# Finer interleaving of shifted-score tiles, guest transposes and value products in the attention pipeline

A Trainium2 kernel in raw Bass, reviewed for correctness before it was run.

## The reference

~~~python
import numpy as np
import jax
import jax.numpy as jnp
def _softmax(x, axis=-1):
    return jax.nn.softmax(x, axis=axis)
def _gelu(x):
    return jax.nn.gelu(x, approximate=True)
def _silu(x):
    return jax.nn.silu(x)
def _sigmoid(x):
    return jax.nn.sigmoid(x)
def _layernorm(x, axis=-1, eps=1e-05):
    m = jnp.mean(x, axis=axis, keepdims=True)
    v = jnp.var(x, axis=axis, keepdims=True)
    return (x - m) / jnp.sqrt(v + eps)
def _scatter_add(tgt, idx, src, axis=0):
    return tgt.at[idx].add(src)
def _segment_sum(src, seg, n):
    return jax.ops.segment_sum(src, seg, n)
kernel_name = 'mk_xattn_ffn_d1_seqx_r4_1576ee'
def setup_inputs(seed: int=0):
    np.random.seed(seed)
    _w = jnp.asarray
    def _rec_inputs():
        import jax
        import jax.numpy as jnp
        _rk = jax.random.key(seed)
        x = 7.22e-05 + 1 * jax.random.normal(jax.random.fold_in(_rk, 1), (32, 128, 512), jnp.float32)
        _lenS = 128 - jax.random.randint(jax.random.fold_in(_rk, 7), (32,), 0, max(1, 128 // 4) + 1, jnp.int32)
        _lenS2 = 128 - jax.random.randint(jax.random.fold_in(_rk, 8), (32,), 0, max(1, 128 // 4) + 1, jnp.int32)
        _ctx_2048P = jax.random.normal(jax.random.fold_in(_rk, 11), (32, 16, 512), jnp.float32)
        _ctx_2048c = jax.random.dirichlet(jax.random.fold_in(_rk, 511), 0.3 * jnp.ones((16,), jnp.float32), (32, 128))
        _ctx_2048t = jnp.einsum('bsk,bkd->bsd', _ctx_2048c, _ctx_2048P)
        _ctx_2048t = _ctx_2048t * jax.lax.rsqrt(jnp.mean(jnp.square(_ctx_2048t)) + 1e-12) * 0.953939
        ctx_2048 = 4.13588e-05 + 0.999923 * (_ctx_2048t + 0.3 * jax.random.normal(jax.random.fold_in(_rk, 611), (32, 128, 512), jnp.float32))
        return (x, ctx_2048)
    x, ctx_2048 = _rec_inputs()
    def _L0_xattn_setup():
        import jax, jax.numpy as jnp
        import numpy as np
        N_HEAD = 8
        key = jax.random.key(seed)
        k1, k2, k3 = jax.random.split(key, 3)
        b, d, m = (4, 256, 512)
        c, n = (256, 512)
        q = jax.random.normal(k1, (b, d, m), dtype=jnp.float32)
        k = jax.random.normal(k2, (d // d * b, d, n), dtype=jnp.float32).reshape(b, d, n)
        v = jax.random.normal(k3, (b, c, n), dtype=jnp.float32)
        return {'q': q, 'k': k, 'v': v}
    _L0_xattn_all = _L0_xattn_setup()
    _L0_xattn_in = {k: v for k, v in _L0_xattn_all.items() if k in ()}
    del _L0_xattn_all
    def _L0_ffn_setup():
        import jax, jax.numpy as jnp
        import numpy as np
        DIM = 512
        HIDDEN = 2048
        NUM_EXPERTS = 2
        BATCH, SEQ = (4, 256)
        key = jax.random.key(seed)
        k1, k2, k3, k4 = jax.random.split(key, 4)
        x = jax.random.normal(k1, (BATCH, SEQ, DIM), dtype=jnp.float32)
        w_router = jax.random.normal(k2, (NUM_EXPERTS, DIM), dtype=jnp.float32) * (1.0 / np.sqrt(DIM))
        w_fc = jax.random.normal(k3, (NUM_EXPERTS, HIDDEN, DIM), dtype=jnp.float32) * (1.0 / np.sqrt(DIM))
        w_proj = jax.random.normal(k4, (NUM_EXPERTS, DIM, HIDDEN), dtype=jnp.float32) * (1.0 / np.sqrt(HIDDEN))
        return {'x': x, 'w_router': w_router, 'w_fc': w_fc, 'w_proj': w_proj}
    _L0_ffn_all = _L0_ffn_setup()
    _L0_ffn_in = {k: v for k, v in _L0_ffn_all.items() if k in ('w_router', 'w_fc', 'w_proj')}
    del _L0_ffn_all
    return {'x': x, 'ctx_2048': ctx_2048, 'L0_ffn_w_router': _L0_ffn_in['w_router'], 'L0_ffn_w_fc': _L0_ffn_in['w_fc'], 'L0_ffn_w_proj': _L0_ffn_in['w_proj']}
def reference(x, ctx_2048, L0_ffn_w_router, L0_ffn_w_fc, L0_ffn_w_proj):
    import jax
    import jax.numpy as jnp
    def _L0_xattn_ref(q, k, v):
        import jax, jax.numpy as jnp
        import numpy as np
        N_HEAD = 8
        b, d, m = q.shape
        c = v.shape[1]
        h = N_HEAD
        qh = q.reshape(b * h, d // h, m)
        kh = k.reshape(b * h, d // h, -1)
        vh = v.reshape(b * h, c // h, -1)
        scale = 1.0 / jnp.sqrt(jnp.asarray(d // h, dtype=q.dtype))
        qk = jnp.einsum('bdm,bdn->bmn', qh, kh) * scale
        sm = jax.nn.softmax(qk, axis=-1)
        ret = jnp.einsum('bmn,bcn->bcm', sm, vh)
        return ret.reshape(b, c, m)
    def _L0_ffn_ref(x, w_router, w_fc, w_proj):
        import jax, jax.numpy as jnp
        import numpy as np
        DIM = 512
        HIDDEN = 2048
        NUM_EXPERTS = 2
        BATCH, SEQ = (4, 256)
        bsz, seq, dim = x.shape
        num_experts = w_router.shape[0]
        x_flat = x.reshape(-1, dim)
        logits = x_flat @ w_router.T
        probs = jax.nn.softmax(logits, axis=-1)
        top_idx = jnp.argmax(probs, axis=-1)
        top_weight = jnp.take_along_axis(probs, top_idx[:, None], axis=1)[:, 0]
        h = jnp.einsum('nd,ehd->enh', x_flat, w_fc)
        a = jnp.square(jnp.where(h >= 0, h, 0.5 * h))
        expert_out = jnp.einsum('enh,edh->end', a, w_proj)
        mask = (top_idx[None, :] == jnp.arange(num_experts)[:, None]).astype(x.dtype)
        out = jnp.einsum('end,en->nd', expert_out, mask * top_weight[None, :])
        return out.reshape(bsz, seq, dim)
    x = x + _L0_xattn_ref(_layernorm(x, axis=-1), ctx_2048, ctx_2048)
    x = x + _L0_ffn_ref(_layernorm(x, axis=-1), L0_ffn_w_router, L0_ffn_w_fc, L0_ffn_w_proj)
    return x
_drawn_inputs = setup_inputs
def setup_inputs(seed=0):
    import zlib
    import numpy as np
    out = dict(_drawn_inputs(seed))
    spreads = {}
    factors = {}
    for name, (base, spread) in spreads.items():
        noise = np.random.default_rng([zlib.crc32(name.encode()), seed]).standard_normal(out[name].shape)
        drawn = base * np.exp(spread * noise) if base else spread * noise
        out[name] = jnp.asarray(drawn.astype(out[name].dtype))
    for name, factor in factors.items():
        out[name] = (out[name] * factor).astype(out[name].dtype)
    return out
~~~

## The kernel before

This version passed the check below.

Parts that the change does not touch are left out, as marked.

~~~python
from contextlib import ExitStack
import concourse.bass as bass
from concourse import mybir
ALU = mybir.AluOpType
ACT = mybir.ActivationFunctionType
AX = mybir.AxisListType
F32 = mybir.dt.float32
BF16 = mybir.dt.bfloat16
I32 = mybir.dt.int32
F32R = mybir.dt.float32r
P = 128
def wait(eng, sem, value):
    if not isinstance(value, int) or value > 0:
        eng.wait_ge(sem, value)
def build_program(nc, x, ctx, w_router, w_fc, w_proj, out):
    NB, D, M = x.shape
    H = 8
    DH = D // H
    NCH = M // P
    GH = 4
    NG = H // GH
    NQ = NG * NCH
    NE, HID, _ = w_fc.shape
    NTOK = NB * D
    CAP = NTOK + P
    NT = CAP // P
    KC = M // P
    HH = HID // 2
    HS = HH // 512
    HC = HH // P
    HI, LO = 0, 1
    ROW = M + 4
    LEAD = 4
    SPLIT = 6
    KR = SPLIT * DH
    EPS = 1e-5
    SCALE = 1.0 / float(DH) ** 0.5
    RING = 3
    K_PART = [0, 1, 0, 1, 2, 0]
    Q_PART = [0, 0, 1, 1, 0, 2]
    assert D == P and M == 512 and NQ == H and NB == NE * HID // P
    sorted_rows = nc.dram_tensor("sorted_rows", (CAP, ROW), F32, kind="Internal").ap()
    partial = nc.dram_tensor("partial", (CAP, M), F32, kind="Internal").ap()
    up_t = nc.dram_tensor("up_t", (2, P, NE, 2, KC, HH), F32, kind="Internal").ap()
    down_t = nc.dram_tensor("down_t", (2, P, NE, 2, HC, M), F32, kind="Internal").ap()
# ... lines 46 to 49 left out
    def wfc_block(n):
        return wfc_rows[(n // 8) % 2 * (HID // P) + n // 16 * HC + n % 8]
    def wpr_block(n):
        return wpr_rows[n // 4, :, bass.ds((n % 4) * 512, 512)]
    with ExitStack() as outer:
        def sem(name):
            return outer.enter_context(nc.semaphore(name))
        def psum(name, shape):
            return outer.enter_context(nc.psum_tensor(name, shape, F32))
        def keep(name, shape, dt):
            return outer.enter_context(nc.sbuf_tensor(name, shape, dt))
        s_pair = [psum("s_pair0", [P, 2, 512]), psum("s_pair1", [P, 2, 512])]
        st_bank = [psum("st_bank0", [P, 512]), psum("st_bank1", [P, 512])]
        o_bank, m_bank = psum("o_bank", [P, 512]), psum("m_bank", [P, 512])
        ident = keep("ident", [P, P], F32)
# ... lines 65 to 70 left out
        def sb(name, shape, dt):
            return inner.enter_context(nc.sbuf_tensor(name, shape, dt))
        kst = sb("kst", [P, RING, H, M], BF16)
        qst = sb("qst", [P, RING, H, M], BF16)
        probs = sb("probs", [P, 4, GH, M], F32)
        x_in = sb("x_in", [P, M], F32)
        c_in = sb("c_in", [P, M], F32)
        x_res = sb("x_res", [P, M], F32)
        kparts = sb("kparts", [P, 3, M], BF16)
        qparts = sb("qparts", [P, 3, M], BF16)
        krest = sb("krest", [P, M], F32)
        qrest = sb("qrest", [P, M], F32)
        qf = sb("qf", [P, M], F32)
# ... lines 84 to 90 left out
        o_norm = sb("o_norm", [P, NCH, D], F32)
        rsum = sb("rsum", [P, NCH, GH], F32)
        row = sb("row", [P, ROW], F32)
        weighted = sb("weighted", [P, M], F32)
# ... lines 95 to 108 left out
        neg_b = sb("neg_b", [P, 1], F32)
        ranks = sb("ranks", [P, 2], F32)
        slot = sb("slot", [P, 1], I32)
        pad_row = sb("pad_row", [P, ROW], F32)
# ... lines 113 to 122 left out
        def sb2(name, shape, dt):
            return second.enter_context(nc.sbuf_tensor(name, shape, dt))
# ... lines 125 to 140 left out
        h_bank = [s_pair[0][:, 0, :], s_pair[1][:, 0, :]]
        at_bank, y_bank, xt_bank = st_bank, o_bank, m_bank
        x_loaded, c_loaded, res_loaded = sem("x_loaded"), sem("c_loaded"), sem("res_loaded")
        wr_loaded = sem("wr_loaded")
        wst_loaded = [sem("wst_loaded0"), sem("wst_loaded1")]
        const_a, const_ready = sem("const_a"), sem("const_ready")
        v_const = sem("v_const")
        wdiff_ready = sem("wdiff_ready")
        k1_done, krest_done, k2_done, k3_done = (sem(n) for n in ("k1_done", "krest_done", "k2_done", "k3_done"))
        q1_done, qrest_done, q2_done, q3_done = (sem(n) for n in ("q1_done", "qrest_done", "q2_done", "q3_done"))
        stats1_done, mv1_done, ve1_done, rstd1_done, q_done = (
            sem(n) for n in ("stats1_done", "mv1_done", "ve1_done", "rstd1_done", "q_done"))
        k_stacked, q_stacked = sem("k_stacked"), sem("q_stacked")
        scored, maxed, head_copied = sem("scored"), sem("maxed"), sem("head_copied")
        max_t, c1_done, crest_done, c2_done, c_stacked = (
            sem(n) for n in ("max_t", "c1_done", "crest_done", "c2_done", "c_stacked"))
        shifted, exped, pv_done = sem("shifted"), sem("exped"), sem("pv_done")
        v_t, v_half = sem("v_t"), [sem("v_half0"), sem("v_half1")]
        o_moved = [sem("o_moved0"), sem("o_moved1")]
# ... lines 160 to 163 left out
        stats2_done, mv2_done, ve2_done, rstd2_done = (
            sem(n) for n in ("stats2_done", "mv2_done", "ve2_done", "rstd2_done"))
        ldiff_done, one_done, ranked, nega_done, negb_done = (
            sem(n) for n in ("ldiff_done", "one_done", "ranked", "nega_done", "negb_done"))
        slot_done, count_done, token_done, row_done, scattered = (
            sem(n) for n in ("slot_done", "count_done", "token_done", "row_done", "scattered"))
        guest_read = sem("guest_read")
        pad_a, pad_done, table_a, table_done, padded = (
            sem(n) for n in ("pad_a", "pad_done", "table_a", "table_done", "padded"))
# ... lines 173 to 188 left out
        def has(b):
            return not isinstance(b, int) or 0 <= b < NB
        def iterations(eng, emit):
            for it in range(-3, 2):
# ... lines 193 to 205 left out
        def score_head(it, s):
            return (it + 1, s + LEAD) if s < H - LEAD else (it + 2, s + LEAD - H)
        def guests(it, s):
            counts = [it + (s > 1), it + (s > 3), it + 3 + (s > 5), it - 1 + (s > 6)]
            if isinstance(it, int):
                return sum(min(max(n, 0), NB) for n in counts)
            return it * 4 + (2 + (s > 1) + (s > 3) + (s > 5) + (s > 6))
        def settled(eng):
            eng.sem_inc(passed, 1)
        block = outer.enter_context(nc.Block())
        @block.sync
        def _(sp):
            sp.dma_start(weighted[:, :], w_router[0].partition_broadcast(P)).then_inc(wr_loaded, 16)
            sp.dma_start(wdiff[:, :], w_router[1].partition_broadcast(P)).then_inc(wr_loaded, 16)
            def load_inputs(b):
                wait(sp, krest_done, b)
                wait(sp, k1_done, b)
                wait(sp, v_t, b)
                sp.dma_start(c_in[:, :], ctx_dh[b]).then_inc(c_loaded, 16)
                wait(sp, q_done, b)
                sp.dma_start(x_in[:, :], x_dh[b]).then_inc(x_loaded, 16)
# ... lines 227 to 229 left out
            def step(it):
                if has(it + 2):
                    b = it + 2
                    wait(sp, shifted, (b - RING + 1) * NQ * GH)
                    settled(sp)
                    wait(sp, k3_done, b + 1)
                    for n, part in enumerate(K_PART):
                        if part == 0:
                            wait(sp, k1_done, b + 1)
                        if part == 1:
                            wait(sp, k2_done, b + 1)
                        sp.dma_start(kst[n * DH:(n + 1) * DH, b % RING, :, :],
                                     kparts[:, part, :]).then_inc(k_stacked, 16)
                if has(it - 1):
                    wait(sp, mid_done, it - 1)
# ... lines 245 to 265 left out
            def store_weights(it, w):
                if w == 0:
                    def dst(part):
                        return up_t[it // 16, :, (it // 8) % 2, part, :, bass.ds(it % 8 * P, P)]
                else:
                    def dst(part):
                        return down_t[(it % 4) // 2, :, it // 16, part, bass.ds((it % 2) * 4, 4),
                                      bass.ds((it // 4) % 4 * P, P)]
                sp.wait_ge(w_split[w], it + 1)
# ... lines 275 to 296 left out
            def load_rows(n):
                if not isinstance(n, int) or n >= 3:
                    sp.wait_ge(y_done, n - 2)
                    settled(sp)
                wait(sp, rows_loaded, 16 * n)
                if not isinstance(n, int):
                    settled(sp)
                sp.dma_start(rows_in[:, n % 3, :],
# ... lines 305 to 309 left out
            def load_part(n):
                sp.wait_ge(part_loaded, 16 * (n - NT)) if not isinstance(n, int) or n > NT else None
                if not isinstance(n, int):
                    settled(sp)
                sp.dma_start(part_in[:, n % 3, :],
# ... lines 315 to 331 left out
            with sp.Fori(NT + 2, 2 * NT) as n:
                load_rows(n)
                load_part(n)
        @block.gpsimd
        def _(pool):
            pool.memset(ident[:, :], 0.0).then_inc(const_a, 1)
            pool.memset(upper[:, :], 1.0).then_inc(const_a, 1)
            pool.memset(ones[:, :], 1.0).then_inc(const_ready, 1)
            pool.memset(neghalf[:, :], -0.5).then_inc(const_ready, 1)
            pool.wait_ge(const_a, 2)
            pool.affine_select(out=ident[:, :], in_=ident[:, :], compare_op=ALU.not_equal, fill=1.0, base=0,
                               pattern=[[-1, P]], channel_multiplier=1).then_inc(const_ready, 1)
            pool.affine_select(out=upper[:, :], in_=upper[:, :], compare_op=ALU.is_gt, fill=0.0, base=0,
                               pattern=[[1, P]], channel_multiplier=-1).then_inc(const_ready, 1)
            pool.iota(ident_i[:, :], pattern=[[0, 1]], base=0, channel_multiplier=1).then_inc(const_ready, 1)
            pool.iota(starts_i[:, :], pattern=[[P, NT]], base=0, channel_multiplier=0).then_inc(const_ready, 1)
            pool.wait_ge(const_ready, 6)
            def power(dst, var, tmp, have, mid, done, b):
                pool.wait_ge(have, b + 1)
                settled(pool)
                pool.tensor_scalar(tmp[:, :], var, EPS, None, ALU.add).then_inc(mid, 1)
                pool.wait_ge(mid, b + 1)
                pool.tensor_tensor(dst, tmp[:, :], neghalf[:, :], ALU.pow).then_inc(done, 1)
            def values(b, g):
                wait(pool, pv_done, NQ * (b - 1) + NCH * (g + 1))
                pool.wait_ge(guest_read, guests(b - 3, 6))
                pool.tensor_copy(vt[:, g * GH:(g + 1) * GH, :, 0:DH],
                                 vt_next[:, b % RING, g * GH:(g + 1) * GH, :, :]).then_inc(v_half[g], 1)
            def split_weights(it, w):
                pool.wait_ge(w_rounded[w], it + 1)
                wait(pool, w_stored[w], 32 * it)
                pool.tensor_tensor(w_lo[w][:, :, :], w_raw[w][:, :, :], w_hi[w][:, :, :].bitcast(F32),
                                   ALU.subtract).then_inc(w_split[w], 1)
            def step(it):
                b = it + 3
                if has(it):
                    values(it, 1)
                if has(b):
                    pool.wait_ge(k1_done, b + 1)
                    wait(pool, k2_done, b)
                    pool.tensor_tensor(krest[:, :], c_in[:, :], kparts[:, 0, :], ALU.subtract).then_inc(krest_done, 1)
                    power(rstd1[:, :], mv1[:, 1:2], ve1, mv1_done, ve1_done, rstd1_done, b)
                if has(it - 1):
                    power(row[:, M + 1:M + 2], row[:, M + 1:M + 2], ve2, mv2_done, ve2_done, rstd2_done, it - 1)
                if has(it):
                    split_weights(it, 0)
                if has(b):
                    pool.wait_ge(k2_done, b + 1)
                    pool.wait_ge(krest_done, b + 1)
                    pool.tensor_tensor(kparts[:, 2, :], krest[:, :], kparts[:, 1, :], ALU.subtract).then_inc(k3_done, 1)
                if has(it + 1):
                    values(it + 1, 0)
                if has(it):
                    split_weights(it, 1)
                if has(b):
                    pool.wait_ge(q1_done, b + 1)
                    wait(pool, q2_done, b)
                    pool.tensor_tensor(qrest[:, :], qf[:, :], qparts[:, 0, :], ALU.subtract).then_inc(qrest_done, 1)
                    pool.wait_ge(q2_done, b + 1)
                    pool.wait_ge(qrest_done, b + 1)
                    pool.tensor_tensor(qparts[:, 2, :], qrest[:, :], qparts[:, 1, :], ALU.subtract).then_inc(q3_done, 1)
                if has(it - 1):
                    pool.wait_ge(slot_done, it)
                    pool.wait_ge(row_done, it)
                    settled(pool)
                    pool.indirect_dma_start(
                        out=sorted_rows[:, :], out_offset=bass.IndirectOffsetOnAxis(ap=slot[:, 0:1], axis=0),
                        in_=row[:, :], in_offset=None).then_inc(scattered, 16)
            iterations(pool, step)
            pool.wait_ge(pad_done, 1)
            pool.indirect_dma_start(
                out=sorted_rows[:, :], out_offset=bass.IndirectOffsetOnAxis(ap=pad_slot[:, 0:1], axis=0),
                in_=pad_row[:, :], in_offset=None).then_inc(padded, 16)
            with pool.Fori(NT, 2 * NT) as n:
                pool.wait_ge(y_done, n + 1)
                settled(pool)
                pool.indirect_dma_start(
                    out=out[:, :], out_offset=bass.IndirectOffsetOnAxis(ap=y_token[:, 0:1], axis=0),
                    in_=y_out[:, :], in_offset=None, bounds_check=NTOK - 1, oob_is_err=False).then_inc(y_stored, 16)
            pool.wait_ge(y_stored, 16 * NT)
        @block.scalar
        def _(sc):
            def exps(b, q):
                for hh in range(GH):
                    n = (b * NQ + q) * GH + hh
                    sc.wait_ge(shifted, n + 1)
                    if hh == 0:
                        wait(sc, pv_done, b * NQ + q - 3)
                    nc.scalar.activation(probs[:, q % 4, hh, :], st_bank[hh % 2][:, :], ACT.Exp,
                                         scale=SCALE).then_inc(exped, 1)
            def step(it):
                b = it + 3
                for s in range(NQ):
                    if s == 0 and has(it - 1):
                        o_evac(it - 1, 1)
                    if s == 4 and has(it):
                        o_evac(it, 0)
                    if s < NQ - 1 and has(it):
                        exps(it, s + 1)
                    if s == NQ - 1 and has(it + 1):
                        exps(it + 1, 0)
                    if s == 1 and has(it):
                        take_weights(it, 0)
                    if s == 2 and has(b):
                        sc.wait_ge(c_loaded, 16 * (b + 1))
                        wait(sc, k_stacked, 16 * SPLIT * b)
                        nc.scalar.activation(kparts[:, 0, :], c_in[:, :], ACT.Copy).then_inc(k1_done, 1)
                    if s == 3 and has(it):
                        take_weights(it, 1)
                    if (s == 2 or s == 4) and has(it):
                        round_weights(it, (s - 2) // 2)
                    if s == 4 and has(b):
                        sc.wait_ge(krest_done, b + 1)
                        nc.scalar.activation(kparts[:, 1, :], krest[:, :], ACT.Copy).then_inc(k2_done, 1)
                    if s == 5 and has(b):
                        sc.wait_ge(v_t, b + 1)
                        wait(sc, v_half[1], b - RING + 1)
                        nc.scalar.activation(
                            vt_next[:, b % RING, :, :, :].rearrange("p h c d -> p c h d"),
                            st_bank[0][:, :].rearrange("p (c d h) -> p c h d", c=NCH, h=H),
                            ACT.Copy).then_inc(guest_read, 1)
                    if s == 5 and has(b):
                        sc.wait_ge(q_done, b + 1)
                        wait(sc, q_stacked, 16 * SPLIT * b)
                        nc.scalar.activation(qparts[:, 0, :], qf[:, :], ACT.Copy).then_inc(q1_done, 1)
                    if s == 6 and has(it - 1):
                        sc.wait_ge(ranked, it)
                        wait(sc, count_done, it - 1)
                        nc.scalar.activation(ranks[:, :], st_bank[0][:, 0:2], ACT.Copy).then_inc(guest_read, 1)
                    if s == 7 and has(b):
                        sc.wait_ge(qrest_done, b + 1)
                        nc.scalar.activation(qparts[:, 1, :], qrest[:, :], ACT.Copy).then_inc(q2_done, 1)
            def take_weights(it, w):
                sc.wait_ge(w_t[w], it + 1)
                wait(sc, w_split[w], it)
                nc.scalar.activation(w_raw[w][:, :, :], st_bank[0][:, :].rearrange("p (k n) -> p k n", k=NCH),
                                     ACT.Copy).then_inc(guest_read, 1)
            def round_weights(it, w):
                sc.wait_ge(guest_read, guests(it, 2 + 2 * w))
                wait(sc, w_stored[w], 32 * it)
                nc.scalar.activation(w_hi[w][:, :, :], w_raw[w][:, :, :], ACT.Copy).then_inc(w_rounded[w], 1)
            def o_evac(b, g):
                sc.wait_ge(pv_done, NQ * b + NCH * (g + 1))
                wait(sc, o_t[g], b)
                nc.scalar.activation(o_sb[:, g, :], o_bank[:, :], ACT.Copy).then_inc(o_moved[g], 1)
            iterations(sc, step)
            nc.scalar.activation(left_mark[:, :], neghalf[:, :], ACT.Copy).then_inc(scalar_left, 1)
            sc.wait_ge(vector_left, 1)
            def round_rows(n):
                sc.wait_ge(f_t, n + 1)
                wait(sc, h_done, HS * n)
                nc.scalar.activation(f_lnt[:, HI, :, :], xt_bank[:, :].rearrange("p (k n) -> p k n", k=KC),
                                     ACT.Copy).then_inc(f_hi_done, 1)
            def tile(n, more=True):
                sc.wait_ge(absd_done, n + 1)
                wait(sc, den_done, n)
                nc.scalar.activation(expd[:, :], absd[:, :], ACT.Exp, scale=-1.0).then_inc(expd_done, 1)
                def turned(hs):
                    m = n * HS + hs
                    sc.wait_ge(a_t, m + 1)
                    wait(sc, y_psum, m - 1)
                    nc.scalar.activation(act_t[:, HI, 4 * hs:4 * hs + 4, :],
                                         at_bank[hs % 2][:, :].rearrange("p (k n) -> p k n", k=4),
                                         ACT.Copy).then_inc(a_hi_done, 1)
                def slice_(hs):
                    m = n * HS + hs
                    sc.wait_ge(h_done, m + 1)
                    nc.scalar.activation(half_h[:, hs % 2, :], h_bank[hs % 2], ACT.Copy,
                                         scale=0.5).then_inc(half_done, 1)
                    sc.wait_ge(leaky_done, m + 1)
                    wait(sc, a_t, m - 1)
                    nc.scalar.activation(act[:, hs % 2, :], leaky[:, hs % 2, :], ACT.Square).then_inc(act_done, 1)
                slice_(0)
                turned(0)
                slice_(1)
                if more:
                    round_rows(n + 1)
                turned(1)
            round_rows(0)
            tiles(sc, tile)
        @block.tensor
        def _(pe):
            pe.wait_ge(const_ready, 6)
            pe.wait_ge(v_const, 2)
            def transposed(b, src, dst, done):
                for k in range(NCH):
                    last = nc.tensor.transpose(dst[:, k * P:(k + 1) * P], src[:, k * P:(k + 1) * P], ident[:, :])
                last.then_inc(done, 1)
            def score(b, h, j):
                n = (b * H + h) * 2 + j // 2
                if h == 0 and j == 0:
                    pe.wait_ge(k_stacked, 16 * SPLIT * (b + 1))
                    pe.wait_ge(q_stacked, 16 * SPLIT * (b + 1))
                if j % 2 == 0:
                    wait(pe, maxed, n - 1)
                last = nc.tensor.matmul(s_pair[j // 2][:, j % 2, :], qst[0:KR, b % RING, h, j * P:(j + 1) * P],
                                        kst[0:KR, b % RING, h, :], start=True, stop=True)
                if j % 2 == 1:
                    last.then_inc(scored, 1)
            def shift(it, s, b, q, hh):
                n = (b * NQ + q) * GH + hh
                h, c = (q // NCH) * GH + hh, q % NCH
                if q == 0 and hh == 0:
                    pe.wait_ge(c_stacked, 32 * (b + 1))
                wait(pe, exped, n - 1)
                if hh == 0:
                    wait(pe, guest_read, guests(it, s))
                nc.tensor.matmul(st_bank[hh % 2][:, :], kst[0:KR + 2, b % RING, h, c * P:(c + 1) * P],
                                 qst[0:KR + 2, b % RING, h, :], start=True, stop=True).then_inc(shifted, 1)
            def product(b, q):
                g, c = q // NCH, q % NCH
                pe.wait_ge(exped, (b * NQ + q + 1) * GH)
                if c == 0:
                    pe.wait_ge(v_half[g], b + 1)
                    if g == 0:
                        wait(pe, o_moved[1], b)
                    else:
                        pe.wait_ge(o_moved[0], b + 1)
                for hh in range(GH):
                    last = nc.tensor.matmul(o_bank[32 * hh:32 * hh + 32, :], vt[:, g * GH + hh, c, :],
                                            probs[:, q % 4, hh, :], start=(c == 0), stop=(c == NCH - 1))
                last.then_inc(pv_done, 1)
            def guest(it, s):
                if (s == 1 or s == 3) and has(it):
                    w = s // 2
                    pe.wait_ge(wst_loaded[w], 16 * (it + 1))
                    bank_clear(it, s)
                    transposed(it, wst[w], st_bank[0], w_t[w])
                if s == 5 and has(it + 3):
                    pe.wait_ge(c_loaded, 16 * (it + 4))
                    bank_clear(it, s)
                    transposed(it + 3, c_in, st_bank[0], v_t)
                if s == 6 and has(it - 1):
                    pe.wait_ge(one_done, it)
                    bank_clear(it, s)
                    nc.tensor.matmul(st_bank[0][:, 0:1], upper[:, :], to_one[:, :], start=True, stop=True)
                    nc.tensor.matmul(st_bank[0][:, 1:2], ones[:, :], to_one[:, :], start=True,
                                     stop=True).then_inc(ranked, 1)
            def bank_clear(it, s):
                n = (it * NQ + s + 1) * GH
                wait(pe, exped, made_tiles(n + 3))
                wait(pe, guest_read, guests(it, s))
            def made_tiles(n):
                return min(n, NB * NQ * GH) if isinstance(n, int) else n
            def made(n):
                return min(n, NB) if isinstance(n, int) else n
            def step(it):
                for s in range(NQ):
                    sb_, sh = score_head(it, s)
                    tb, tq = (it, s + 1) if s < NQ - 1 else (it + 1, 0)
                    for j in range(NCH):
                        if has(tb):
                            shift(it, s, tb, tq, j)
                        if has(sb_):
                            score(sb_, sh, j)
                    guest(it, s)
                    if has(it):
                        product(it, s)
                    if s == 0 and has(it - 1):
                        pe.wait_ge(o_moved[1], it)
                        pe.wait_ge(o_normed[0], it)
                        transposed(it - 1, o_sb[:, 1, :], m_bank, o_t[1])
                    if s == 2 and has(it - 1):
                        pe.wait_ge(o_normed[1], it)
                        for k in range(NCH):
                            last = nc.tensor.transpose(m_bank[:, k * P:(k + 1) * P], o_norm[:, k, :], ident[:, :])
                        last.then_inc(o_back, 1)
                    if s == 4 and has(it + 1):
                        pe.wait_ge(maxed, (it + 2) * H * 2)
                        pe.wait_ge(head_copied, it + 2)
                        wait(pe, mid_done, it)
                        nc.tensor.transpose(m_bank[0:H * NCH, 0:P], maxes[:, :], ident[:, :]).then_inc(max_t, 1)
                    if s == 6 and has(it):
                        pe.wait_ge(o_moved[0], it + 1)
                        wait(pe, crest_done, made(it + 2))
                        wait(pe, mid_done, it)
                        transposed(it, o_sb[:, 0, :], m_bank, o_t[0])
            iterations(pe, step)
            pe.wait_ge(scalar_left, 1)
            pe.wait_ge(vector_left, 1)
            pe.wait_ge(table_done, 1)
            def flip(n):
                pe.wait_ge(f_ln_done, n + 1)
                wait(pe, f_t_moved, n)
                transposed(n, f_ln, xt_bank, f_t)
            PRODUCTS = ((HI, HI), (LO, HI), (HI, LO))
            def tile(n, more=True):
                expert = pe.value_load(expert_of[0:1, bass.ds(n % NT, 1)], min_val=0, max_val=NE - 1)
                def up(hs):
                    m = n * HS + hs
                    wait(pe, leaky_done, m - 1)
                    for k in range(KC):
                        for a, w in PRODUCTS:
                            last = nc.tensor.matmul(h_bank[hs % 2], f_lnt[:, a, k, :],
                                                    up_sb[:, expert, w, k, hs * 512:(hs + 1) * 512],
                                                    start=(k == 0 and (a, w) == PRODUCTS[0]),
                                                    stop=(k == KC - 1 and (a, w) == PRODUCTS[-1]))
                    last.then_inc(h_done, 1)
                pe.wait_ge(f_t_moved, n + 1)
                if isinstance(n, int) and n % NT == 0:
                    pe.wait_ge(up_loaded[0], 32 * (n // NT + 1))
                up(0)
                before = expert_before(n)
                down(n - 1, before, 0)
                turn(n, 0)
                up(1)
                if more:
                    flip(n + 1)
                down(n - 1, before, 1)
                turn(n, 1)
            def expert_before(n):
                if isinstance(n, int) and n == 0:
                    return None
                return pe.value_load(expert_of[0:1, bass.ds((n + NT - 1) % NT, 1)], min_val=0, max_val=NE - 1)
            def turn(n, hs):
                m = n * HS + hs
                pe.wait_ge(act_done, m + 1)
                wait(pe, a_t_moved, m - 1)
                transposed(n, act[:, hs % 2, :], at_bank[hs % 2], a_t)
            def down(n, expert, hs):
                if isinstance(n, int) and n < 0:
                    return
                if isinstance(n, int) and n % NT == 0 and hs == 0:
                    pe.wait_ge(down_loaded[0], 32 * (n // NT + 1))
                pe.wait_ge(a_t_moved, n * HS + hs + 1)
                if hs == 0:
                    wait(pe, y_done, n)
                for k in range(4 * hs, 4 * hs + 4):
                    for a, w in PRODUCTS:
                        last = nc.tensor.matmul(y_bank[:, :], act_t[:, a, k, :], down_sb[:, expert, w, k, :],
                                                start=(k == 0 and (a, w) == PRODUCTS[0]),
                                                stop=(k == HC - 1 and (a, w) == PRODUCTS[-1]))
                last.then_inc(y_psum, 1)
            flip(0)
            for p in range(2):
                tile(p * NT)
                pe.wait_ge(up_loaded[1], 32 * (p + 1))
                tile(p * NT + 1)
                pe.wait_ge(down_loaded[1], 32 * (p + 1))
                with pe.Fori(p * NT + 2, (p + 1) * NT - p) as n:
# ... lines 672 to 677 left out
        def _(dve):
# ... lines 679 to 689 left out
            def norm(b, g):
                dve.wait_ge(o_t[g], b + 1)
                got = m_bank[:, :].rearrange("p (j h r) -> p j h r", j=NCH, h=GH)
                nc.vector.reciprocal(rsum[:, :, :], got[:, :, :, DH]).then_inc(rsum_done[g], 1)
                dve.wait_ge(rsum_done[g], b + 1)
                nc.vector.tensor_tensor(
                    o_norm[:, :, g * GH * DH:(g + 1) * GH * DH].rearrange("p j (h r) -> p j h r", h=GH),
                    got[:, :, :, 0:DH], rsum[:, :, :].unsqueeze(3).to_broadcast([P, NCH, GH, DH]),
                    ALU.mult).then_inc(o_normed[g], 1)
            def maxima(b, h, pair):
                dst = max_head if h < LEAD else maxes
                dve.wait_ge(scored, (b * H + h) * 2 + pair + 1)
                nc.vector.reduce_max(dst[:, h * NCH + 2 * pair:h * NCH + 2 * pair + 2], s_pair[pair][:, :, :],
                                     AX.X).then_inc(maxed, 1)
            def step(it):
                b = it + 3
                for s in range(NQ):
                    if s == 0 and has(it + 1):
                        wait(dve, max_t, it + 1)
# ... lines 709 to 751 left out
            def route(b):
# ... lines 753 to 756 left out
                dve.wait_ge(ldiff_done, b + 1)
                wait(dve, ranked, b)
                nc.vector.tensor_scalar(to_one[:, :], row[:, M + 2:M + 3], 0.0, None, ALU.is_gt).then_inc(one_done, 1)
            def shifts(b):
# ... lines 761 to 769 left out
            def place(b):
                dve.wait_ge(guest_read, guests(b + 1, 7))
                wait(dve, token_done, b)
                wait(dve, count_done, b)
                nc.vector.scalar_tensor_tensor(out=neg_a[:, :], in0=ranks[:, 0:1], scalar=count1[:, 0:1],
                                               in1=token[:, :], op0=ALU.add, op1=ALU.subtract).then_inc(nega_done, 1)
                nc.vector.scalar_tensor_tensor(out=neg_b[:, :], in0=token[:, :], scalar=float(CAP - 1),
# ... lines 777 to 784 left out
                nc.vector.tensor_scalar(token[:, :], token[:, :], float(P), None, ALU.add).then_inc(token_done, 1)
                nc.vector.tensor_tensor(count1[:, :], count1[:, :], ranks[:, 1:2], ALU.add).then_inc(count_done, 1)
            iterations(dve, step)
            dve.wait_ge(pad_a, 1)
            dve.wait_ge(count_done, NB)
            nc.vector.memset(pad_row[:, M + 3:M + 4].bitcast(I32), NTOK).then_inc(pad_a, 1)
            nc.vector.tensor_scalar(pad_f[:, :], count1[:, :], -1.0, float(NTOK), ALU.mult, ALU.add).then_inc(pad_a, 1)
# ... lines 792 to 833 left out
            def sum_up(i, second):
                dve.wait_ge(y_psum, (i + 1) * HS)
                dve.wait_ge(top_done, i + 1)
                if not second or (isinstance(i, int) and i == NT):
                    wait(dve, part_stored, 16 * i)
                else:
                    dve.wait_ge(y_stored, 16 * (i - NT))
                so_far = rows_in[:, i % 3, 0:M]
# ... lines 842 to 847 left out
            def tile(i, second_before, more=True):
# ... lines 849 to 853 left out
                if more:
                    take(i + 1)
                if not isinstance(i, int) or i > 0:
                    sum_up(i - 1, second_before)
                weigh(i)
# ... lines 859 to 868 left out
_INS = ["x", "ctx_2048", "L0_ffn_w_router", "L0_ffn_w_fc", "L0_ffn_w_proj"]
def kernel(**inputs):
# ... lines 871 to 876 left out
    for name in _INS:
        a = np.ascontiguousarray(inputs[name])
        arrays[f"in_{name}"] = a
        args.append(nc.dram_tensor(f"in_{name}", a.shape, _mybir.dt.from_np(a.dtype), kind="ExternalInput").ap())
    batches, rows, feats = inputs["x"].shape
    out = nc.dram_tensor("out", (batches * rows, feats), _mybir.dt.float32, kind="ExternalOutput").ap()
    build_program(nc, *args, out)
    r = run_bass_kernel_spmd(nc, [arrays], core_ids=[0])
    return r.results[0]["out"].reshape(batches, rows, feats)
~~~

## The change

The attention loop lends `st_bank[0]` to "guest" work: weight and context transposes and the rank matmuls. The change places each guest, and the product of the step, between the first and second pair of shifted-score tiles. TensorE then has work while ScalarE runs the exponentials, and a guest waits for one tile instead of a whole step. ScalarE's step is reordered to match: two exponentials, the guest's read, two exponentials, then the slack work, with the output evacuations and the second rounding of q moved earlier.

~~~diff
--- before.py
+++ after.py
@@ -410,10 +410,13 @@
                     in_=y_out[:, :], in_offset=None, bounds_check=NTOK - 1, oob_is_err=False).then_inc(y_stored, 16)
             pool.wait_ge(y_stored, 16 * NT)
         @block.scalar
         def _(sc):
-            def exps(b, q):
-                for hh in range(GH):
+            def exps(it, s, heads):
+                b, q = (it, s + 1) if s < NQ - 1 else (it + 1, 0)
+                if not has(b):
+                    return
+                for hh in heads:
                     n = (b * NQ + q) * GH + hh
                     sc.wait_ge(shifted, n + 1)
                     if hh == 0:
                         wait(sc, pv_done, b * NQ + q - 3)
@@ -421,47 +424,43 @@
                                          scale=SCALE).then_inc(exped, 1)
             def step(it):
                 b = it + 3
                 for s in range(NQ):
-                    if s == 0 and has(it - 1):
-                        o_evac(it - 1, 1)
-                    if s == 4 and has(it):
-                        o_evac(it, 0)
-                    if s < NQ - 1 and has(it):
-                        exps(it, s + 1)
-                    if s == NQ - 1 and has(it + 1):
-                        exps(it + 1, 0)
-                    if s == 1 and has(it):
-                        take_weights(it, 0)
-                    if s == 2 and has(b):
-                        sc.wait_ge(c_loaded, 16 * (b + 1))
-                        wait(sc, k_stacked, 16 * SPLIT * b)
-                        nc.scalar.activation(kparts[:, 0, :], c_in[:, :], ACT.Copy).then_inc(k1_done, 1)
-                    if s == 3 and has(it):
-                        take_weights(it, 1)
-                    if (s == 2 or s == 4) and has(it):
-                        round_weights(it, (s - 2) // 2)
-                    if s == 4 and has(b):
-                        sc.wait_ge(krest_done, b + 1)
-                        nc.scalar.activation(kparts[:, 1, :], krest[:, :], ACT.Copy).then_inc(k2_done, 1)
+                    exps(it, s, (0, 1))
+                    if (s == 1 or s == 3) and has(it):
+                        take_weights(it, s // 2)
                     if s == 5 and has(b):
                         sc.wait_ge(v_t, b + 1)
                         wait(sc, v_half[1], b - RING + 1)
                         nc.scalar.activation(
                             vt_next[:, b % RING, :, :, :].rearrange("p h c d -> p c h d"),
                             st_bank[0][:, :].rearrange("p (c d h) -> p c h d", c=NCH, h=H),
                             ACT.Copy).then_inc(guest_read, 1)
+                    if s == 6 and has(it - 1):
+                        sc.wait_ge(ranked, it)
+                        wait(sc, count_done, it - 1)
+                        nc.scalar.activation(ranks[:, :], st_bank[0][:, 0:2], ACT.Copy).then_inc(guest_read, 1)
+                    exps(it, s, (2, 3))
+                    if (s == 2 or s == 4) and has(it):
+                        round_weights(it, (s - 2) // 2)
+                    if s == 2 and has(b):
+                        sc.wait_ge(c_loaded, 16 * (b + 1))
+                        wait(sc, k_stacked, 16 * SPLIT * b)
+                        nc.scalar.activation(kparts[:, 0, :], c_in[:, :], ACT.Copy).then_inc(k1_done, 1)
+                    if s == 3 and has(it):
+                        o_evac(it, 0)
+                    if s == 4 and has(b):
+                        sc.wait_ge(krest_done, b + 1)
+                        nc.scalar.activation(kparts[:, 1, :], krest[:, :], ACT.Copy).then_inc(k2_done, 1)
                     if s == 5 and has(b):
                         sc.wait_ge(q_done, b + 1)
                         wait(sc, q_stacked, 16 * SPLIT * b)
                         nc.scalar.activation(qparts[:, 0, :], qf[:, :], ACT.Copy).then_inc(q1_done, 1)
-                    if s == 6 and has(it - 1):
-                        sc.wait_ge(ranked, it)
-                        wait(sc, count_done, it - 1)
-                        nc.scalar.activation(ranks[:, :], st_bank[0][:, 0:2], ACT.Copy).then_inc(guest_read, 1)
-                    if s == 7 and has(b):
+                    if s == 6 and has(b):
                         sc.wait_ge(qrest_done, b + 1)
                         nc.scalar.activation(qparts[:, 1, :], qrest[:, :], ACT.Copy).then_inc(q2_done, 1)
+                    if s == 7 and has(it):
+                        o_evac(it, 1)
             def take_weights(it, w):
                 sc.wait_ge(w_t[w], it + 1)
                 wait(sc, w_split[w], it)
                 nc.scalar.activation(w_raw[w][:, :, :], st_bank[0][:, :].rearrange("p (k n) -> p k n", k=NCH),
@@ -533,10 +532,10 @@
                 h, c = (q // NCH) * GH + hh, q % NCH
                 if q == 0 and hh == 0:
                     pe.wait_ge(c_stacked, 32 * (b + 1))
                 wait(pe, exped, n - 1)
-                if hh == 0:
-                    wait(pe, guest_read, guests(it, s))
+                if hh == 2:
+                    wait(pe, guest_read, guests(it, s + 1))
                 nc.tensor.matmul(st_bank[hh % 2][:, :], kst[0:KR + 2, b % RING, h, c * P:(c + 1) * P],
                                  qst[0:KR + 2, b % RING, h, :], start=True, stop=True).then_inc(shifted, 1)
             def product(b, q):
                 g, c = q // NCH, q % NCH
@@ -568,9 +567,9 @@
                     nc.tensor.matmul(st_bank[0][:, 1:2], ones[:, :], to_one[:, :], start=True,
                                      stop=True).then_inc(ranked, 1)
             def bank_clear(it, s):
                 n = (it * NQ + s + 1) * GH
-                wait(pe, exped, made_tiles(n + 3))
+                wait(pe, exped, made_tiles(n + 1))
                 wait(pe, guest_read, guests(it, s))
             def made_tiles(n):
                 return min(n, NB * NQ * GH) if isinstance(n, int) else n
             def made(n):
@@ -583,11 +582,12 @@
                         if has(tb):
                             shift(it, s, tb, tq, j)
                         if has(sb_):
                             score(sb_, sh, j)
-                    guest(it, s)
-                    if has(it):
-                        product(it, s)
+                        if j == 1:
+                            guest(it, s)
+                            if has(it):
+                                product(it, s)
                     if s == 0 and has(it - 1):
                         pe.wait_ge(o_moved[1], it)
                         pe.wait_ge(o_normed[0], it)
                         transposed(it - 1, o_sb[:, 1, :], m_bank, o_t[1])
~~~

## The check

The check is the build for the chip, then a run in the instruction-level simulator with its race detector on. The run must end, and the outputs must be finite and agree with the reference within bounds. The ways it can end:

A. it passes
B. a data race: two accesses to the same memory (SBUF, PSUM or DRAM) that nothing orders, a PSUM bank conflict among them
C. a semaphore race: a wait that different increments can meet, or an increment or clear that is not ordered with a wait and can change what the wait sees
D. deadlock or hang: instructions wait on each other for ever, whether the build finds the cycle, the simulator stops, or the run times out
E. NaN or inf turns up in an output or on the way
F. wrong values: finite, but they differ from the reference by more than the check allows
G. a read of memory that was never written or still holds another tile's data, or an access out of bounds
H. the build refuses the kernel: no space, an operand or instruction that the hardware rules do not allow, or a check of the builder such as low-precision accumulation
I. the chip stops the program with an error

## The review, before the run

**Who shares `st_bank[0]`.** TensorE writes tiles hh=0 and hh=2 and the guests at s=1, 3, 5 and 6. ScalarE reads all of them. The orders needed are tile 0 → exp → guest → guest read → tile 2 → exp → next tile 0.

- **Guest after tile 0.** `bank_clear` now waits `made_tiles(n + 1)`, with n the first tile of this step. That is the exp of tile 0, which is enough. Past the last tile it clips to 1024, the real total.
- **Tile 2 after the guest.** `if hh == 2: wait(pe, guest_read, guests(it, s + 1))` counts this step's guest. At it=0, s=1 it is 1+0+3+0 = 4: three context reads and one weight read. Correct.
- **Tile 0 after an earlier guest.** The explicit wait is gone. The cover is `wait(pe, exped, n - 1)`: tile n-2 is the previous step's tile 2, which itself waited for the guest. This holds only if the previous step had tiles.

**First tile of all.** It is `shift(-1, 7, 0, 0, 0)`, so n=0, `exped` is asked for -1, and no wait is emitted. No earlier step had tiles, but `st_bank[0]` has been in use. At it=-3, -2 and -1, s=5 runs `transposed(it + 3, c_in, st_bank[0], v_t)`, and ScalarE copies the bank into `vt_next`.

The guest at it=-1 (b=2) waits `guest_read` ≥ 2 in `bank_clear`, so the first two reads are ordered. The third is not. The old hh=0 wait was guests(-1, 7) = 0+0+3+0 = 3 and covered exactly this read. Now only tile 2 asks for 3, after tile 0 has overwritten the bank.

**Search for another chain to that tile.**
- `c_stacked` ≥ 32 comes from the maxima, the `max_t` transpose at s=4, VectorE's shift constants and SP's DMAs. None needs ScalarE's s=5 copy.
- The score waits (`maxed`, `k_stacked`, `q_stacked` for b=1) rest on ScalarE work of it=-2 and on VectorE.
- After the copy, ScalarE signals `q1_done` = 3 and `q2_done` = 3. These feed q stacking for b=2, which TensorE needs only at it=0, s=4. SP cannot stack that q before `c_stacked` of batch 0: in the old version q2 followed exponentials that needed `c_stacked`, so that order would have hung.
- `values(0, 0)` on Pool waits for one guest read, and TensorE consumes its result only at it=0.
- SP's `load_inputs` waits `v_t`, which is TensorE's own increment and not the read.

So ScalarE's read of `st_bank[0]` and TensorE's write of the whole bank are unordered. The PSUM page of the Trainium skill says engines on one bank and quadrant must be separated by software. The DMA latency behind `c_stacked` probably keeps the values right in time, but a race detector looks for order. This place deserves the least trust.

**Deadlock.**
- `product(it, 4)` needs `o_moved[0]` ≥ it+1. `o_evac(it, 0)` at the end of s=3 needs product 3, issued mid-step 3, and `o_t[0]` ≥ it, given at s=6 of the previous trip. Safe.
- `product(it, 0)` needs `o_moved[1]` ≥ it, now given at the end of s=7 of the previous trip. Safe.
- q2 at s=6 needs `qrest_done`. Pool reaches it after q1 (s=5), `w_rounded[1]` (s=4), `pv_done` 8·it+4 and `mv2_done`. VectorE's statistics must precede `one_done`. Safe.
- The s=6 guest waits `one_done` before scores j=2, 3 of s=6. If VectorE calls `route` after the second maximum of s=6, this is a cycle. That call is in the omitted part, so it stays a residual risk.

**Other buffers.**
- `probs`: the four-slot wait `pv_done` ≥ 8b+q-3 is kept.
- `o_sb` is guarded by `o_t[g]`, and `o_bank` by `o_moved`.
- `w_raw` is guarded by `w_split`. `round_weights` counts guests(it, 2) and guests(it, 4), both after the right read.
- `qparts[:, 1, :]` is still written after the `q_stacked` wait at s=5.
- Totals of `exped`, `guest_read`, `o_moved` and `q2_done` are unchanged.
- Shapes, dtypes, memory and arithmetic are unchanged.

Chances: A 13%, B 69%, C 2%, D 12%, E 1%, F 1%, G 1%, H 1%, I 0%.

Forecast: B

## The result

The version failed with a data race.

~~~text
PsumBankConflict: PSUM bank conflict (core 0): PE WRITE(st_bank0) and the earlier Activation READ(st_bank0) both use PSUM bank 4, partitions 0-31, and nothing orders them: the earlier instruction is Activation instruction #13 and engine PE is only synchronized with Activation instructions through #11. Two engines may not access one 2048-byte PSUM bank within the same 32-partition quadrant at the same time, reads included and whether or not their bytes overlap (here partitions 0-127 on Activation and 0-127 on PE): the bank is one single-ported RAM per partition and the hardware does not arbitrate. On trn2 the NEFF runs to completion and NRT reports TRAINIUM_NC_ERROR_TYPE_PSUM_COLLISION (NRT_EXEC_COMPLETED_WITH_ERR, code 1004), a colliding read can return corrupted data and a colliding Activation or DVE write is mostly dropped; measured for every pairing of a PE write, an Activation read or write and a DVE read or write in one block, clean across quadrants and across banks. Order the two with a semaphore wait, or put them on different banks. (neuron-cc's scheduler fences such pairs, in a pass concourse does not run; Tile serializes the accesses to each PSUM bank.)
Prior Instruction I-1073 : ACT Activation wait:S[v_t]>=3 out=[dt.float32@vt_next_set+1024:[[1536, 128], [16, 4], [64, 8], [1, 16]]] in=[dt.float32@st_bank0_set:[[512, 128], [128, 4], [1, 8], [8, 16]], 0, 1, 0] func=ActivationFunctionType.Copy  update:S[guest_read]++1
Current Instruction I-2153 :  PE Matmult wait:S[c_stacked]>=32 out=[dt.float32@st_bank0_set:[[512, 128], [1, 512]]] in=[dt.bfloat16@qst_set:[[12288, 98], [1, 512]], dt.bfloat16@kst_set:[[12288, 98], [1, 128]]] start_tensor_calc=True stop_tensor_calc=True tile_size=(128, 128) tile_position=(0, 0)  update:S[shifted]++1
~~~

## The repair

A later version passed the same check. Against the failing version:

~~~diff
--- before.py
+++ after.py
@@ -529,18 +529,20 @@
                     last.then_inc(scored, 1)
             def shift(it, s, b, q, hh):
                 n = (b * NQ + q) * GH + hh
                 h, c = (q // NCH) * GH + hh, q % NCH
                 if q == 0 and hh == 0:
                     pe.wait_ge(c_stacked, 32 * (b + 1))
                 wait(pe, exped, n - 1)
                 if hh == 2:
                     wait(pe, guest_read, guests(it, s + 1))
+                if isinstance(n, int) and n == 0:
+                    wait(pe, guest_read, guests(it, s))
                 nc.tensor.matmul(st_bank[hh % 2][:, :], kst[0:KR + 2, b % RING, h, c * P:(c + 1) * P],
                                  qst[0:KR + 2, b % RING, h, :], start=True, stop=True).then_inc(shifted, 1)
             def product(b, q):
                 g, c = q // NCH, q % NCH
                 pe.wait_ge(exped, (b * NQ + q + 1) * GH)
                 if c == 0:
                     pe.wait_ge(v_half[g], b + 1)
                     if g == 0:
                         wait(pe, o_moved[1], b)
~~~

## Why

**The fault.** The change deleted, in `shift`, the lines `if hh == 0:` / `wait(pe, guest_read, guests(it, s))`. It put `if hh == 2:` / `wait(pe, guest_read, guests(it, s + 1))` in their place. Tile 0 of a step then depends on an earlier step's tile 2 having waited for that step's guest. The very first tile has no earlier step with tiles.

**The two accesses.** The message names the ScalarE copy into `vt_next` with `wait:S[v_t]>=3`. `sc.wait_ge(v_t, b + 1)` gives b=2, so the trip is it=-1, at s=5. It reads all of `st_bank[0]`.

The TensorE matmul waits `S[c_stacked]>=32`. That is `pe.wait_ge(c_stacked, 32 * (b + 1))` with b=0, so q=0 and hh=0. It is issued at it=-1, s=7, where `(tb, tq)` is `(it + 1, 0)`.

**The waits on that matmul.** Here n = 0, and `wait(pe, exped, n - 1)` asks for -1, so `wait` emits nothing. Only `c_stacked` is left.

ScalarE issues five activations per trip while b is in range and no tiles exist: k1, k2, the `vt_next` copy, q1 and q2. Trips -3 and -2 make ten. In trip -1, k1 is #11, k2 is #12 and the copy is #13, counting from one. The message says TensorE is synchronized only through #11, so neither k2 nor the copy is covered.

The earlier reads of this kind are covered. The guest at it=-1, s=5 calls `bank_clear`, which waits guests(-1, 5) = 0+0+2+0 = 2. The third read is the one that nothing waits for before tile 0 is written; the first later wait for it stands at tile 2.

In the version before, the deleted wait asked guests(-1, 7) = 0+0+3+0 = 3 ahead of tile 0, which is exactly this read.

**The repair.** It adds `if isinstance(n, int) and n == 0:` / `wait(pe, guest_read, guests(it, s))` before the matmul. At it=-1, s=7 the value is 3. The first three increments of `guest_read` are the three `vt_next` copies, issued in order by one engine. Reaching 3 therefore means that the third read is complete. This is a real order between the read and the write, so it cures the race and does not merely silence the check.

The wait does not block for ever: the repaired version ran to its end. The third copy needs `v_t` ≥ 3, and TensorE issued that transpose at s=5, before s=7 in its own order.

One wait is enough for the loop. For every later tile 0, the preceding step had a tile 2. TensorE itself waited there for guests(it, s + 1), which includes that step's guest.

**Lines that have nothing to do with it.** The repair leaves alone ScalarE's new order, `made_tiles(n + 1)` in `bank_clear`, and the guest and product moved under `if j == 1:`. All of them stand in the version that passed. Its pass also shows that moving the guest at s=6 ahead of later scores does not hang.

**Not settled.** The evidence does not say which wait carries TensorE as far as #11, since parts of the sync and vector code are left out. It also does not say how far apart in time the read and the write fell.

## On a chip

It could do harm on a chip: the PSUM page of the Trainium skill says that a TensorE write and a ScalarE read on one bank and quadrant at the same time raise a collision error with status 1004, and that the read mostly returns wrong data. The code shows that a write landing early would put shifted-score data into batch 2's values in `vt_next`. Whether the stacking DMA behind `c_stacked` would in practice keep the two apart was not run.

## The review in hindsight

The review was right, and on the exact pair of instructions. The deciding step was to take "The cover is `wait(pe, exped, n - 1)`" and test it where no earlier step had tiles. It evaluated the wait at n=0 as -1, saw that nothing is emitted, and noticed that the bank had already carried three context guests. It then computed guests(-1, 7) = 3, which showed that the removed wait had covered this read, and it searched the other semaphores for a second chain before settling.

One detail of that search is left open. It traced the score waits back to "ScalarE work of it=-2 and on VectorE", while the message shows TensorE synchronized through #11, which counts to the first activation of it=-1. The review does not say which chain, VectorE's or another, reaches that far, but it is still short of #13, so the conclusion stands.

The 12% on a deadlock rested on where VectorE calls `route`, in an omitted part. The repaired version keeps that order and passed.

## What to carry to other kernels

When a wait is moved to a later point in a pipelined step and the earlier point is left to an inherited order, evaluate the inherited order on the first trip with real numbers. A wait helper that emits nothing for zero or negative counts gives no order there. Check whether the buffer was already in use by prologue work before the main sequence begins. A PSUM bank lent to other work needs a semaphore order, direct or inherited, between any two engines' accesses to the same quadrant of it, reads included, whatever the likely timing.
